# A change to a kernel

A Trainium2 kernel in raw Bass. Each change is traced through the code before it is run; then its result is given, and at the end why.

## The inputs

From the reference program:

~~~python
kernel_name = 'mk_adaln_attn_ffn_d2_seqx_r4_0ed9b6'
~~~

The reference program's inputs, by name, type and shape:

~~~text
x: float32 [4, 512, 512]
fside_BxSxS_0: float32 [4, 512, 512]
cond_512: float32 [4, 128]
L0_cond_w: float32 [512]
L0_cond_u: float32 [512]
L0_attn_Wq: float32 [512, 2048]
L0_attn_Wk: float32 [512, 2048]
L0_attn_Wv: float32 [512, 2048]
L0_attn_Wg: float32 [512, 48]
L0_attn_Wo: float32 [2048, 512]
L0_cond2_w: float32 [512]
L0_cond2_u: float32 [512]
L0_ffn_router_w: float32 [8, 512]
L0_ffn_gate_w: float32 [8, 352, 512]
L0_ffn_up_w: float32 [8, 352, 512]
L0_ffn_down_w: float32 [8, 512, 352]
L1_cond_w: float32 [512]
L1_cond_u: float32 [512]
L1_attn_w_attn: float32 [512, 1536]
L1_attn_b_attn: float32 [1536]
L1_attn_w_proj: float32 [512, 512]
L1_attn_b_proj: float32 [512]
L1_cond2_w: float32 [512]
L1_cond2_u: float32 [512]
L1_ffn_W0: float32 [2048, 512]
L1_ffn_bias0: float32 [2048]
L1_ffn_W1: float32 [512, 2048]
L1_ffn_bias1: float32 [512]
~~~

## The kernel

This version passes the check below. Parts that the changes do not touch are left out, as marked.

~~~python
from contextlib import ExitStack
import numpy as np
import concourse.bass as bass
from concourse import mybir
ALU = mybir.AluOpType
ACT = mybir.ActivationFunctionType
AX = mybir.AxisListType.X
F32 = mybir.dt.float32
F16 = mybir.dt.float16
BF16 = mybir.dt.bfloat16
I32 = mybir.dt.int32
P = 128
B, T, C = 4, 512, 512
CC = C // P
TT = T // P
# ... lines 16 to 22 left out
H0, D0 = 16, 128
NBLK, BLK = 8, 64
WIN = 64
H1, D1 = 16, 32
HPC = P // D1
E, I = 8, 352
# ... lines 29 to 33 left out
WSCALE = 64.0
# ... lines 35 to 47 left out
TILE_SLOT = (0, 1, 3, 2)
# ... lines 49 to 78 left out
class Wkv:
    def __init__(self, k, ctx, name, tiles, slots, raws=1, apart=None, scans=None, decays=None, front=None):
# ... lines 81 to 84 left out
        def sb(n, s):
            return ctx.enter_context(nc.sbuf_tensor(f"{name}_{n}", s, F32))
# ... lines 87 to 121 left out
    def act_log(self, act, u, slot, b, n, stores):
# ... lines 123 to 125 left out
        act.activation(self.nl[slot][:, 1, :], self.backward_sum(u, 0), ACT.Ln,
                       scale=self.constant("omd", b, n)).then_inc(self.s["ln"], 1)
# ... lines 128 to 132 left out
    def pool_ekv(self, pool, tile, u):
        pool.wait_ge(self.s["ek"], u + 1)
        pool.tensor_tensor(self.ekv[:], self.ek[:], self.kt[tile][:], ALU.mult).then_inc(self.s["ekv"], 1)
    def pool_eukv(self, pool, tile, u):
        pool.wait_ge(self.s["euk"], u + 1)
        pool.tensor_tensor(self.eukv[:], self.euk[:], self.kt[tile][:], ALU.mult).then_inc(self.s["eukv"], 1)
# ... lines 139 to 164 left out
    def dve_euk(self, dve, u, b, n):
# ... lines 166 to 168 left out
        dve.tensor_scalar(self.euk[:], self.raw(u)[:], self.constant("eu", b, n), self.constant("cap", b, n),
                          ALU.mult, ALU.min).then_inc(s["euk"], 1)
# ... lines 171 to 181 left out
    def dve_forward_ek(self, dve, u, b, n):
# ... lines 183 to 186 left out
        dve.tensor_tensor_scan(self.forward_sums(u)[:, 0, :], self.decay(b, n), self.ek[:], 0.0,
                               ALU.mult, ALU.add).then_inc(s["scan"], 1)
    def dve_forward_ekv(self, dve, u, b, n):
        s = self.s
        dve.wait_ge(s["ekv"], u + 1)
        dve.tensor_tensor_scan(self.forward_sums(u)[:, 1, :], self.decay(b, n), self.ekv[:], 0.0,
                               ALU.mult, ALU.add).then_inc(s["scan"], 1)
        dve.wait_ge(s["scan"], u * 2 + 2)
        dve.tensor_scalar(self.tail[:], self.forward_sums(u)[:, :, T - 1], self.constant("beyond", b, n), None,
                          ALU.mult).then_inc(s["tail"], 1)
    def dve_backward(self, dve, u, b, n, m):
        s = self.s
        if m == 0:
            dve.wait_ge(s["tail"], u + 1)
            if not (isinstance(u, int) and u == 0):
                dve.wait_ge(s["ln" if self.apart is None else "den"], u)
                dve.wait_ge(s["num"], u)
        dve.tensor_tensor_scan(self.backward_sum(u, m)[:, ::-1], self.decay(b, n, not self.in_front(u)),
                               self.forward_sums(u)[:, m, ::-1], self.tail[:, m:m + 1],
                               ALU.mult, ALU.add).then_inc(s["back"], 1)
# ... lines 207 to 217 left out
def wkv_setup(k):
# ... lines 219 to 222 left out
    with ExitStack() as tmp:
        def sb(n, s):
            return tmp.enter_context(nc.sbuf_tensor("ws_" + n, s, F32))
# ... lines 226 to 231 left out
        with nc.Block() as block:
# ... lines 233 to 238 left out
            def _(act):
# ... lines 240 to 243 left out
                act.activation(dk[:], ew[:], ACT.Exp, scale=-1.0).then_inc(act_step, 1)
# ... lines 245 to 271 left out
class RouterInput:
    def __init__(self, k, ctx):
        def sb(n, s):
            return ctx.enter_context(k.nc.sbuf_tensor(n, s, F32, side="right"))
        k.yr = sb("router_y", [P, B, CC, T])
        k.logits = sb("router_logits", [P, NT, E])
        k.top = sb("router_top", [P, NT, 8])
def layer0_attn(k):
    nc, d = k.nc, k.d
    G = H0 // CC
    HEADS = B * H0
    GROUPS = B * CC
    with ExitStack() as ctx:
        def sb(n, s, dt=F32):
            return ctx.enter_context(nc.sbuf_tensor("a0_" + n, s, dt))
        zeros = sb("zeros", [P, C])
        wraw = k.yr[:, 1].rearrange("p c n -> p (c n)")[:, 0:3 * CC * D0].rearrange(
            "p (m c n) -> p m c n", m=3, c=CC)
        wr = sb("wr", [P, CC, E])
        w16 = sb("w16", [P, 2, 2, 3, CC, D0], F16)
        wo16 = sb("wo16", [P, 2, CC, G, C], F16)
# ... lines 293 to 324 left out
        wo_raw = (acc, k.yr[:, 0])
        banks = ctx.enter_context(nc.psum_tensor("ps0_s", [P, 3, 512], F32))
        ps = [banks[:, i, :] for i in range(3)]
        psq = [ctx.enter_context(nc.psum_tensor(f"ps0_q{i}", [P, 512], F32)) for i in range(2)]
# ... lines 329 to 349 left out
        def cols(t, j, lo=0, hi=None):
            bank, c0 = score_columns0(j)
            hi = P * (j + 1) if hi is None else hi
            return t[bank][:, c0 + lo:c0 + hi] if isinstance(t, list) else t[:, bank, c0 + lo:c0 + hi]
        def win(t, j):
            return cols(t, j, max(0, P * j - WIN))
        def wcols(t, j):
            lo = 0 if j else WIN
            return t[:, j, lo:] if len(t.shape) == 3 else t[:, lo:]
        def window_exp(j):
            return {0: pso[:, 0:P], 3: pso[:, P:P + 3 * BLK], 2: pso[:, P + 3 * BLK:], 1: ewn1[:]}[j]
        def wo_piece(m):
            return wo_raw[min(m // G, 1)][:, m % G, :]
# ... lines 363 to 370 left out
        kept = nc.dram_tensor("wqkv0_split", [H0] + list(w16.shape[:1]) + list(w16.shape[2:]), F16)
# ... lines 372 to 374 left out
        def slot_of(p):
            return p // H0, p // G, p % G
        def has_next(p):
            return p < HEADS - H0
        def output_of(p):
            return p - (G + 2) if p >= G + 2 else None
        def late_piece(p):
            return {2: 8, 3: 9, 4: 10, 5: 11, 8: 12, 9: 13, 10: 14, 11: 15}.get(p)
        LATE = (B - 1) * CC
        OUTPUTS = GROUPS * CC
        def late_of(p):
            m = p - (HEADS - H0)
            return m if 0 <= m < LATE else None
        def late_terms(m):
            if m < LATE:
                return (yf[:], wkv.kt[0][:]) if m % 2 else (wkv.nl[0][:, 0, :], wkv.nl[0][:, 1, :])
            t = (wkv.nl[0], ra, rb, wkv.nl[1])[m - LATE]
# ... lines 392 to 397 stand in the diff
            @block.sync
            def _(sp):
                def weights(h):
                    src = d["wqkv0"][h].rearrange("p k c n -> p k c n")
                    sp.dma_start(wraw[:], src).then_inc(s["wraw"], 16)
                def keep(h):
                    sp.dma_start(kept[h], w16[:, h % 2]).then_inc(s[f"w_kept{h % 2}"], 16)
                def fetch(g):
                    sp.wait_ge(s["vproj"], g - 1)
                    sp.dma_start(w16[:, g % 2], kept[g % H0]).then_inc(s[f"w_ready{g % 2}"], 16)
# ... lines 408 to 439 left out
                def wo_load(c):
                    sp.dma_start(wo_raw[min(c, 1)][:], d["wo"][:, c * G:(c + 1) * G]).then_inc(s[f"wo_raw{min(c, 1)}"], 16)
# ... lines 442 to 448 left out
                sp.dma_start(wr[:], d["router"]).then_inc(s["router"], 16)
# ... lines 450 to 454 left out
                sp.wait_ge(s["wo_lo"], G)
                for co in range(CC):
                    residual(0, co)
                sp.wait_ge(s["wo_lo"], 2 * G)
                wo_load(2)
                for p in range(HEADS):
# ... lines 461 to 463 left out
                    if p + 1 < H0:
                        sp.wait_ge(s[f"w_ready{(p + 1) % 2}"], ready(p + 1))
# ... lines 466 to 468 left out
                    elif p + 1 < HEADS:
                        if p + 1 == H0:
                            for parity in range(2):
                                sp.wait_ge(s[f"w_kept{parity}"], 16 * (H0 // 2))
                        fetch(p + 1)
                    if p == 6:
                        sp.wait_ge(s["wo_lo"], 3 * G)
# ... lines 476 to 481 left out
                    if late_of(p) is not None:
                        if p == HEADS - H0:
                            sp.wait_ge(s["yf"], B * CC)
                            sp.wait_ge(s["ylo"], B * CC)
                            sp.wait_ge(wkv.stored[1], 16 * LATE)
                        late_load(late_of(p))
                sp.wait_ge(s["y"], LATE)
# ... lines 489 to 498 left out
            def _(pool):
# ... lines 500 to 516 left out
                def y_low(b, c):
                    n = b * CC + c
                    pool.wait_ge(s["yhi"], n + 1)
                    pool.tensor_tensor(y16[b % 2][:, 1, c, :], yf[:], y16[b % 2][:, 0, c, :],
                                       ALU.subtract).then_inc(s["ylo"], 1)
                def o_low(g):
                    group, i = divmod(g, G)
                    pool.wait_ge(s["o_hi"], g + 1)
                    pool.tensor_tensor(o16[:, group % 2, 1, i, :], of[:], o16[:, group % 2, 0, i, :],
                                       ALU.subtract).then_inc(s["o_lo"], 1)
                def split(h):
                    pool.wait_ge(s["whi"], h + 1)
                    pool.tensor_tensor(w16[:, h % 2, 1], wraw[:], w16[:, h % 2, 0],
                                       ALU.subtract).then_inc(s[f"w_ready{h % 2}"], 16)
                def wo_low(m):
                    pool.wait_ge(s["wo_hi"], m + 1)
                    pool.tensor_tensor(wo16[:, 1, m // G, m % G, :], wo_piece(m), wo16[:, 0, m // G, m % G, :],
                                       ALU.subtract).then_inc(s["wo_lo"], 1)
                def rope(g, n):
                    out = kk[:, NBLK:] if n else q[:]
                    pool.wait_ge(s["swapped"], g * 2 + n + 1)
                    pool.tensor_tensor(rb[:, n, :], rb[:, n, :], rot[:, 2 * n + 1, :],
                                       ALU.mult).then_inc(s["roped"], 1)
# ... lines 540 to 543 left out
                def qk_low(g):
                    pool.wait_ge(s["q_hi"], g + 1)
                    pool.tensor_tensor(q16[:, g % 2, 1], q[:], q16[:, g % 2, 0], ALU.subtract).then_inc(s["qk_lo"], 1)
                    pool.wait_ge(s["k_hi"], g + 1)
                    pool.tensor_tensor(k16[:, g % 2, 1], kk[:], k16[:, g % 2, 0], ALU.subtract).then_inc(s["qk_lo"], 1)
# ... lines 549 to 551 left out
                pool.tensor_tensor(wg16[:, 1], wg[:], wg16[:, 0], ALU.subtract).then_inc(s["wg_lo"], 1)
                split(0)
                for c in range(1, CC):
                    wkv.pool_prepare(pool, c % 2, c)
                    wo_low(2 * c - 2)
                    y_low(0, c - 1)
                    wo_low(2 * c - 1)
                    if c == 1:
                        split(1)
                y_low(0, CC - 1)
                for m in range(2 * CC - 2, 2 * G):
                    wo_low(m)
                wkv.pool_prepare(pool, 0, next_unit(0))
                for p in range(LAST):
# ... lines 566 to 572 left out
                    if i == 1 and p < HEADS:
                        wkv.pool_prepare(pool, 1, this_unit(it))
                    if i == 3 and p + 1 < HEADS - H0:
                        wkv.pool_prepare(pool, 0, next_unit(it + 1))
                    if 1 <= p <= HEADS:
# ... lines 578 to 587 stand in the diff
                o_low(HEADS - 1)
            @block.scalar
            def _(act):
                def split(h):
# ... lines 592 to 601 stand in the diff
                    act.wait_ge(s["wo64"], m + 1)
                    act.activation(wo16[:, 0, m // G, m % G, :], wo_piece(m), ACT.Copy).then_inc(s["wo_hi"], 1)
                def y_log(n):
                    out = front_sg if n < CC else sg[:]
                    act.wait_ge(s["x_loaded"], n * 16 + 16)
                    if n:
                        act.wait_ge(s["yf"], n)
                    act.activation(out, xc[:], ACT.Exp, scale=-1.0).then_inc(s["sig_step"], 1)
                    act.wait_ge(s["sig_step"], n + 1)
                    act.activation(out, out, ACT.Ln, bias=1.0).then_inc(s["sig"], 1)
                def late_log(m):
                    n = B * CC + m
                    b, c = divmod(m, CC)
                    if m < LATE:
                        act.wait_ge(s["x_loaded"], n * 16 + 16)
                    else:
                        act.wait_ge(s["acc"], OUTPUTS - CC + c + 1)
                    y = k.yr[:, b, c, :]
                    act.activation(y, xc[:] if m < LATE else acc[:, c, :], ACT.Exp,
                                   scale=-1.0).then_inc(s["sig_step"], 1)
                    act.wait_ge(s["sig_step"], n + 1)
                    act.activation(y, y, ACT.Ln, bias=1.0).then_inc(s["sig"], 1)
                def late_invert(m):
                    y = k.yr[:, m // CC, m % CC, :]
                    act.wait_ge(s["lsum"], B * CC + m + 1)
                    act.activation(y, y, ACT.Exp, scale=-1.0).then_inc(s["inv"], 1)
                def y_invert(n):
                    out = front_sg if n < CC else sg[:]
                    act.wait_ge(s["lsum"], n + 1)
                    act.activation(out, out, ACT.Exp, scale=-1.0).then_inc(s["inv"], 1)
                def y_high(b, c):
                    act.wait_ge(s["yf"], b * CC + c + 1)
                    act.activation(y16[b % 2][:, 0, c, :], yf[:], ACT.Copy).then_inc(s["yhi"], 1)
# ... lines 635 to 639 left out
                act.activation(wg[:], wg[:], ACT.Copy, scale=WSCALE).then_inc(s["wg64"], 1)
                act.wait_ge(s["wg64"], 1)
                act.activation(wg16[:, 0], wg[:], ACT.Copy).then_inc(s["wg_hi"], 1)
# ... lines 643 to 654 left out
                def swap(g, n):
                    act.wait_ge(s["cosed"], g * 2 + n + 1)
                    act.activation(rb[0:64, n, :], psq[n][64:P, :], ACT.Copy)
                    act.activation(rb[64:P, n, :], psq[n][0:64, :], ACT.Copy).then_inc(s["swapped"], 1)
                def gates(b):
                    act.wait_ge(s["gates_raw"], b + 1)
                    act.activation(gate_raw[:], psv[:, 0:TT * 3 * H0].rearrange("p (t n) -> p t n", t=TT), ACT.Exp,
                                   scale=-1.0 / WSCALE).then_inc(s["gates_step"], 1)
# ... lines 663 to 665 left out
                    act.activation(gate_raw[:], gate_raw[:], ACT.Exp, scale=-1.0).then_inc(s["gates_sig"], 1)
                def exps(g):
                    for bank, tiles in BANK_TILES0:
# ... lines 669 to 672 left out
                        for j in tiles:
                            n = TILE_SLOT[j]
                            act.activation(cols(ps, j), cols(ps, j), ACT.Exp, bias=nmax[:, 0, j:j + 1],
                                           accum_out=sums[:, 1, n:n + 1]).then_inc(s["expd"], 1)
                            act.activation(window_exp(j), wcols(sw, j), ACT.Exp, bias=nmax[:, 1, j:j + 1],
                                           scale=-1.0, accum_out=sums[:, 2, n:n + 1]).then_inc(s["expd"], 1)
                def take_v(g):
                    act.wait_ge(s["vproj"], g + 1)
                    act.activation(v[:, g % 2].rearrange("p t n -> p (t n)"), psv[:], ACT.Copy,
                                   scale=1.0 / WSCALE).then_inc(s["v_sb"], 1)
                def qk_high(g):
# ... lines 684 to 686 left out
                    act.activation(q16[:, g % 2, 0], q[:], ACT.Copy).then_inc(s["q_hi"], 1)
                    act.wait_ge(s["ksum"], g + 1)
                    act.activation(k16[:, g % 2, 0], kk[:], ACT.Copy).then_inc(s["k_hi"], 1)
                def turn(g):
                    for m in range(3):
                        act.wait_ge(s["turned"], g * 3 + m + 1)
                        w = 256 if m == 2 else 512
                        act.activation(tt_[:, m, 0:w], ps[m][:, 0:w], ACT.Copy).then_inc(s["t_sb"], 1)
                def take_o(g):
                    group, i = divmod(g, G)
# ... lines 697 to 699 left out
                    act.activation(of[:], pso[:], ACT.Copy).then_inc(s["of"], 1)
                    act.wait_ge(s["of"], g + 1)
                    act.activation(o16[:, group % 2, 0, i, :], of[:], ACT.Copy).then_inc(s["o_hi"], 1)
                for p in range(LAST):
# ... lines 704 to 706 left out
                    if p % H0 == 2 and p < HEADS:
# ... lines 708 to 711 left out
                        take_v(p - 1)
                        qk_high(p - 1)
                    if i == 0 and has_next(p):
                        y_log((b + 1) * CC + it % CC)
# ... lines 716 to 721 stand in the diff
                        nb, _, n = next_at(it)
                        wkv.act_log(act, next_unit(it), 0, nb, n, 0)
                    if i == 2 and p + G < HEADS:
                        nb, nc_, _ = this_at(it + 1)
                        wkv.act_load(act, 1, nb, nc_, this_unit(it) + 1)
                    if i == 3 and has_next(p):
                        y_high(b + 1, it % CC)
                    if i == 3 and p < HEADS:
# ... lines 730 to 738 stand in the diff
                        turn(p - 2)
                    if i == 3 and p < HEADS:
                        wkv.act_store(act, this_unit(it), 1, 1, it // CC, it % CC)
                    if p < HEADS:
# ... lines 743 to 761 stand in the diff
                def gates(b):
                    if b:
                        pe.wait_ge(s["acc"], output_of(b * H0 + 1) + 1)
                    else:
                        pe.wait_ge(s["v_sb"], 1)
                    for t in range(TT):
                        at = TILE_SLOT[t] * 48
                        for c in range(CC):
                            for n, (yp, wp) in enumerate(PARTS):
                                mm = pe.matmul(psv[:, at:at + 48], y16[b % 2][:, yp, c, t * P:(t + 1) * P],
                                               wg16[:, wp, c, :], start=c + n == 0, stop=c == CC - 1 and n == 2)
                    mm.then_inc(s["gates_raw"], 1)
                def project(g):
                    b = g // H0
                    if g % H0 == 0:
                        pe.wait_ge(s["ylo"], b * CC + CC)
                    pe.wait_ge(s[f"w_ready{g % 2}"], ready(g))
                    for n in range(2):
                        if g:
                            pe.wait_ge(s["swapped"], (g - 1) * 2 + n + 1)
                        for c in range(CC):
                            for m, (yp, wp) in enumerate(PARTS):
                                mm = pe.matmul(psq[n][:], w16[:, g % 2, wp, n, c, :], y16[b % 2][:, yp, c, :],
                                               start=c + m == 0, stop=c == CC - 1 and m == 2)
                        mm.then_inc(s["qproj"], 1)
                def project_v(g):
                    b = g // H0
                    for t in range(TT):
                        for c in range(CC):
                            for m, (yp, wp) in enumerate(PARTS):
                                mm = pe.matmul(psv[:, t * D0:(t + 1) * D0], y16[b % 2][:, yp, c, t * P:(t + 1) * P],
                                               w16[:, g % 2, wp, 2, c, :], start=c + m == 0, stop=c == CC - 1 and m == 2)
                    mm.then_inc(s["vproj"], 1)
                def scores(g):
                    pe.wait_ge(s["qk_lo"], g * 2 + 2)
                    for bank, tiles in BANK_TILES0:
                        for j in tiles:
                            lead = NBLK if bank else 0
                            for m, (qp, kp) in enumerate(PARTS):
                                pe.matmul(cols(ps, j, -lead), q16[:, g % 2, qp, j * P:(j + 1) * P],
                                          k16[:, g % 2, kp, NBLK - lead:NBLK + P * (j + 1)], start=m == 0, stop=False)
                            mm = pe.matmul(cols(ps, j, P * j), k.ident_b[:], k.causal_b[:],
                                           start=False, stop=True)
                        if bank == 1:
                            for m, (qp, kp) in enumerate(PARTS):
                                mm = pe.matmul(ps[1][:, 0:NBLK], q16[:, g % 2, qp, 3 * P:4 * P], k16[:, g % 2, kp, 0:NBLK],
                                               start=m == 0, stop=m == 2)
                        mm.then_inc(s["scores"], 1)
                def turn(g):
                    for bank, tiles in ((0, (0,)), (1, (1, 3)), (2, (2,))):
                        if bank == 0:
                            pe.wait_ge(s["p"], g * TT + TT)
                        for m in tiles:
                            _, c0 = turned_columns(m)
                            for j in range(m, TT):
                                mm = pe.transpose(ps[bank][:, c0 + (j - m) * P:c0 + (j - m + 1) * P],
# ... lines 818 to 828 left out
                def output(n):
                    group, co = divmod(n, CC)
                    c = group % CC
                    if co == 0:
                        pe.wait_ge(s["o_lo"], group * G + G)
                        if group < CC:
                            pe.wait_ge(s["wo_lo"], group * G + G)
                    if n:
                        pe.wait_ge(s["acc"], n)
                    output_heads(n, 0, G)
                def output_heads(n, lo, hi):
                    group, co = divmod(n, CC)
                    c = group % CC
                    for h in range(lo, hi):
                        for m, (op, wp) in enumerate(PARTS):
                            mm = pe.matmul(out_bank(n), wo16[:, wp, c, h, co * P:(co + 1) * P], o16[:, group % 2, op, h, :],
                                           start=h + m == 0, stop=h == G - 1 and m == 2)
                    if hi == G:
                        mm.then_inc(s["out_ps"], 1)
                def logits(b):
# ... lines 849 to 855 stand in the diff
                for p in range(LAST):
                    b, it, i = slot_of(p)
                    if p % H0 == 2 and p < HEADS:
                        gates(b)
                    if p >= 2:
                        scores(p - 2)
                    if 1 <= p <= HEADS:
                        if output_of(p - 1) is not None:
                            pe.wait_ge(s["acc"], output_of(p - 1) + 1)
                        if p % H0 == 2:
                            pe.wait_ge(s["gates_step"], b * 2 + 1)
                        project_v(p - 1)
                    if p < HEADS:
                        project(p)
# ... lines 870 to 882 stand in the diff
                        turn(p - 2)
                        values(p - 2)
                for n in (OUTPUTS - 3, OUTPUTS - 2):
                    output_heads(n, 0, G - 1)
                pe.wait_ge(s["o_lo"], HEADS)
                for n in (OUTPUTS - 4, OUTPUTS - 3, OUTPUTS - 2):
# ... lines 889 to 895 stand in the diff
                    terms = front_sg if n < CC else sg[:]
                    dve.wait_ge(s["sig"], n + 1)
                    dve.wait_ge(wkv.s["ln"], u + 1)
                    guarded_log(dve, terms, wkv.nl[0][:, 1, :], terms).then_inc(s["lsum"], 1)
                def late_sum(m):
                    y = k.yr[:, m // CC, m % CC, :]
                    dve.wait_ge(s["sig"], B * CC + m + 1)
                    if m < LATE + CC - 1:
                        dve.wait_ge(*late_loaded(m))
                    else:
                        dve.wait_ge(wkv.s["ln"], 2 * GROUPS)
                        dve.wait_ge(wkv.s["num"], 2 * GROUPS)
                    guarded_log(dve, y, late_terms(m)[1], y).then_inc(s["lsum"], 1)
                def late_condition(m):
                    b, c = divmod(m, CC)
                    y = k.yr[:, b, c, :]
                    dve.wait_ge(s["inv"], B * CC + m + 1)
                    conditioned(dve, y, late_terms(m)[0], wkv.constant("fomd", b, c * LAYERS + 1),
                                y).then_inc(s["y"], 1)
# ... lines 915 to 921 stand in the diff
                        dve.max(k.top[:, i, :], k.logits[:, i, :])
                def condition(n):
                    b, c = divmod(n, CC)
                    dve.wait_ge(s["inv"], n + 1)
                    if n:
# ... lines 927 to 947 left out
                def gates(b):
# ... lines 949 to 952 left out
                    dve.tensor_tensor(gate[:, :, 0, :], gate[:, :, 0, :],
                                      seen[:].unsqueeze(1).to_broadcast([P, H0, TT]), ALU.mult).then_inc(s["gates"], 1)
                def rope(g, n):
# ... lines 956 to 958 left out
                    dve.tensor_tensor(ra[:, n, :], psq[n][:], rot[:, 2 * n, :], ALU.mult).then_inc(s["cosed"], 1)
# ... lines 960 to 963 left out
                def softmax(g, between):
                    b, h = divmod(g, H0)
                    c = g * CMP_STEPS
                    products = (None, ps[1][:, 0:2 * NBLK].rearrange("p (t m) -> p t m", t=2),
                                ps[2][:, 0:2 * (P + NBLK)].rearrange("p (t m) -> p t m", t=2)[:, :, 0:NBLK])
                    for bank, tiles in BANK_TILES0:
                        dve.wait_ge(s["scores"], g * 3 + bank + 1)
                        for j in tiles:
                            dve.tensor_reduce(nmax[:, 0, j:j + 1], cols(ps, j), AX, ALU.max, negate=True)
                            i = dve.tensor_tensor_reduce(out=wcols(sw, j), in0=win(ps, j), in1=wcols(wmask, j),
                                                         scale=-1.0, scalar=3.0e38, op0=ALU.add, op1=ALU.min,
                                                         accum_out=nmax[:, 1, j:j + 1])
                        if bank:
                            slots = slice(4 - 2 * bank, 6 - 2 * bank)
                            i = dve.scalar_tensor_tensor(out=sc[:, slots], in0=products[bank], scalar=1.0 / BLK,
                                                         in1=cmask[:, slots], op0=ALU.mult, op1=ALU.add)
# ... lines 980 to 983 left out
                    dve.tensor_tensor(sc2[:], sc[:], cmax.unsqueeze(2).to_broadcast([P, TT, NBLK]),
                                      ALU.subtract).then_inc(s["cmp_step"], 1)
# ... lines 986 to 993 left out
                    dve.tensor_tensor(coef[:], rsum, gate[:, h], ALU.mult).then_inc(s["cmp_step"], 1)
                    dve.wait_ge(s["cmp_step"], c + 5)
                    dve.tensor_tensor(pc[:], ec, coef[:, 0, :].unsqueeze(2).to_broadcast([P, TT, NBLK]),
                                      ALU.mult).then_inc(s["coef"], 1)
                    dve.wait_ge(s["coef"], g + 1)
                    for j in (3, 2, 1, 0):
                        n = TILE_SLOT[j]
                        dve.scalar_tensor_tensor(
                            out=cols(pt, j).rearrange("p (m n) -> p m n", n=BLK),
                            in0=cols(ps, j).rearrange("p (m n) -> p m n", n=BLK), scalar=coef[:, 1, n:n + 1],
                            in1=pc[:, n, 0:2 * (j + 1)].unsqueeze(2).to_broadcast([P, 2 * (j + 1), BLK]),
                            op0=ALU.mult, op1=ALU.add).then_inc(s["p_step"], 1)
                    for n, j in enumerate((3, 2, 1, 0)):
# ... lines 1007 to 1012 stand in the diff
                    dve.wait_ge(acc_loaded[co], 16 * (group // CC + 1))
                    if group % CC:
                        dve.wait_ge(s["acc"], n - CC + 1)
                    dve.scalar_tensor_tensor(out=acc[:, co, :], in0=out_bank(n), scalar=1.0 / WSCALE, in1=acc[:, co, :],
                                             op0=ALU.mult, op1=ALU.add).then_inc(s["acc"], 1)
                for p in range(LAST):
# ... lines 1019 to 1027 left out
                    def between():
                        if 1 <= p <= HEADS:
                            sum_keys(p - 1)
                        if p % H0 == 2 and p < HEADS:
# ... lines 1032 to 1041 left out
                        if i == 3 and p + 1 < HEADS - H0:
                            nb, _, n = next_at(it + 1)
                            wkv.dve_prepare(dve, next_unit(it + 1), nb, n)
                    if p >= 2:
                        softmax(p - 2, between)
                    else:
                        between()
# ... lines 1049 to 1056 stand in the diff
                        condition((b + 1) * CC + it % CC)
                    if late_of(p - 1) is not None:
# ... lines 1059 to 1071 stand in the diff
class ExpertWeights:
    def __init__(self, k, ctx):
        self.gate_up = ctx.enter_context(k.nc.sbuf_tensor("gate_up", [P, E, 2, CC, I], F32))
        self.down = ctx.enter_context(k.nc.sbuf_tensor("down", [P, E, KI, C], F32))
        self.loaded = [k.sem(f"expert_loaded{e}") for e in range(E)]
# ... lines 1077 to 1093 left out
def moe_route(k, w):
    nc, d = k.nc, k.d
    with ExitStack() as ctx:
        def sb(n, s, dt=F32):
            return ctx.enter_context(nc.sbuf_tensor("mr_" + n, s, dt))
        rows = sb("rows", [P, NT, C])
        logits, top = k.logits, k.top
# ... lines 1101 to 1124 left out
        with nc.Block() as block:
# ... lines 1126 to 1151 left out
            def _(act):
                act.preload_act_table_set("natural_log_exp_and_others")
                def take_rows(b):
                    for t in range(TT):
                        act.wait_ge(s["rows_ps"], b * TT + t + 1)
                        act.activation(rows[:, b * TT + t, :], pst[t][:], ACT.Copy).then_inc(s["rows"], 1)
# ... lines 1158 to 1182 left out
            def _(dve):
# ... lines 1184 to 1189 left out
                dve.tensor_tensor(diff[:], top[:, :, 1], top[:, :, 0], ALU.subtract).then_inc(s["math"], 1)
# ... lines 1191 to 1217 left out
def moe_experts(k, w, w1):
    nc, d = k.nc, k.d
    with ExitStack() as ctx:
        def sb(n, s, dt=F32):
            return ctx.enter_context(nc.sbuf_tensor("me_" + n, s, dt))
# ... lines 1223 to 1247 left out
        with nc.Block() as block:
# ... lines 1249 to 1335 left out
            def _(act):
                def take_x(j):
                    act.wait_ge(s["x_ps"], j + 1)
                    act.activation(xT[:, j % 2, :], psx[:], ACT.Copy).then_inc(s["xT"], 1)
                def sigmoid(j):
# ... lines 1341 to 1343 left out
                    act.activation(sg[:], psg[:, 0:I], ACT.Exp, scale=-1.0).then_inc(s["sig_step"], 1)
# ... lines 1345 to 1347 left out
                    act.activation(sg[:], sg[:], ACT.Exp, scale=-1.0).then_inc(s["sig"], 1)
# ... lines 1349 to 1376 left out
            def _(dve):
                dve.memset(a[:], 0.0).then_inc(s["a_pad"], 1)
                dve.wait_ge(s["a_pad"], 1)
                def mul(j):
                    dve.wait_ge(s["sig"], j + 1)
                    dve.tensor_tensor(gs[:], sg[:], psg[:, 0:I], ALU.mult).then_inc(s["gated"], 1)
                    dve.wait_ge(s["gated"], j + 1)
                    dve.wait_ge(s["up"], j + 1)
                    dve.tensor_tensor(a[:, j % 2, 0:I], gs[:], psu[:, 0:I], ALU.mult).then_inc(s["a"], 1)
# ... lines 1386 to 1419 left out
class Layer1Weights:
    KINDS = 3
    def __init__(self, k, ctx):
        self.k = k
        self.w16 = []
        self.s = {n: k.sem("w1_" + n) for n in ("raw", "w64", "whi", "wlo")}
# ... lines 1426 to 1436 left out
    def act_split(self, act, raw, p):
        act.wait_ge(self.s["raw"], p * 16 + 16)
        act.activation(raw[:], raw[:], ACT.Copy, scale=WSCALE).then_inc(self.s["w64"], 1)
        act.wait_ge(self.s["w64"], p + 1)
        act.activation(self.part(p, 0), raw[:], ACT.Copy).then_inc(self.s["whi"], 1)
    def pool_low(self, pool, raw, p):
        pool.wait_ge(self.s["whi"], p + 1)
        pool.tensor_tensor(self.part(p, 1), raw[:], self.part(p, 0), ALU.subtract).then_inc(self.s["wlo"], 1)
# ... lines 1445 to 1454 left out
def layer1_attn(k, w, early):
    nc, d = k.nc, k.d
    with ExitStack() as ctx:
        def sb(n, s, dt=F32):
            return ctx.enter_context(nc.sbuf_tensor("a1_" + n, s, dt))
        for n in range(CC // 2, CC):
            w.add(ctx, n, "left")
        w16 = w.w16
# ... lines 1463 to 1494 left out
        ps = [[ctx.enter_context(nc.psum_tensor(f"ps1_{a}{i}", [P, 512], F32)) for i in range(3)] for a in range(2)]
        pso = ctx.enter_context(nc.psum_tensor("ps1_o", [P, 512], F32))
        psp = ctx.enter_context(nc.psum_tensor("ps1_p", [P, 512], F32))
# ... lines 1498 to 1504 left out
        SCALE = float(np.float32(1.0) / np.sqrt(np.float32(D1)))
# ... lines 1506 to 1519 left out
        def cols(t, j, lo=0, hi=None):
            bank, c0 = score_columns(j)
            hi = P * (j + 1) if hi is None else hi
# ... lines 1523 to 1541 left out
        with nc.Block() as block:
            @block.sync
            def _(sp):
# ... lines 1545 to 1582 left out
                def batch(b, first):
                    for q in range(CC):
# ... lines 1585 to 1600 left out
                        if q == 2 and not final(b):
                            sp.wait_ge(s["vproj"], b * CC + CC)
# ... lines 1603 to 1630 left out
            def _(pool):
                def y_low(c, n):
                    pool.wait_ge(s["yhi"], n + 1)
                    y = y_of(n)
                    pool.tensor_tensor(y[:, 1, c, :], yf_of(n), y[:, 0, c, :], ALU.subtract).then_inc(s["ylo"], 1)
                def v_low(n, q):
                    pool.wait_ge(s["vhi"], n + 1)
                    pool.tensor_tensor(v16[:, q % 2, 1], vf[:], v16[:, q % 2, 0], ALU.subtract).then_inc(s["vlo"], 1)
                def qk_low(n, kind):
                    pool.wait_ge(s["k_hi" if kind else "q_hi"], n + 1)
                    pool.tensor_tensor(qk16[:, kind, 1], qkf[:, kind], qk16[:, kind, 0],
                                       ALU.subtract).then_inc(s["qk_low"], 1)
# ... lines 1643 to 1648 left out
                def wp_low(c):
                    pool.wait_ge(s["wp_hi"], c + 1)
                    pool.tensor_tensor(wp16[:, 1, c], wp_raw, wp16[:, 0, c], ALU.subtract).then_inc(s["wp_lo"], 1)
# ... lines 1652 to 1667 left out
                def batch(b, first):
                    for q in range(CC):
# ... lines 1670 to 1692 left out
                        if final(b):
                            pool.wait_ge(s["f_hi"], q + 1)
                            pool.tensor_tensor(early.w0[:, 1, q], wp_raw, early.w0[:, 0, q],
                                               ALU.subtract).then_inc(s["f_lo"], 1)
# ... lines 1697 to 1708 left out
            def _(act):
                def y_log(n, side):
# ... lines 1711 to 1716 left out
                    act.activation(sg[:, side, :], x, ACT.Exp, scale=-1.0).then_inc(s["sig_step"], 1)
                    act.wait_ge(s["sig_step"], n + 1)
                    act.activation(sg[:, side, :], sg[:, side, :], ACT.Ln, bias=1.0).then_inc(s["sig"], 1)
                def y_invert(n, side):
                    act.wait_ge(s["lsum"], n + 1)
                    act.activation(sg[:, side, :], sg[:, side, :], ACT.Exp, scale=-1.0).then_inc(s["inv"], 1)
                def y_high(c, n):
                    act.wait_ge(s["yf"], n + 1)
                    act.activation(y_of(n)[:, 0, c, :], yf_of(n), ACT.Copy).then_inc(s["yhi"], 1)
                def take_q(n, q):
                    act.wait_ge(s["qproj"], n + 1)
                    act.activation(qkf[:, 0], psp[:], ACT.Identity, bias=bq[:, q:q + 1],
                                   scale=SCALE / WSCALE).then_inc(s["q"], 1)
                    act.wait_ge(s["q"], n + 1)
                    act.activation(qk16[:, 0, 0], qkf[:, 0], ACT.Copy).then_inc(s["q_hi"], 1)
                def take_k(n, q):
                    act.wait_ge(s["kproj"], n + 1)
                    act.activation(qkf[:, 1], psp[:], ACT.Identity, bias=bqk[:, 1, q:q + 1],
                                   scale=1.0 / WSCALE).then_inc(s["k"], 1)
                    act.wait_ge(s["k"], n + 1)
                    act.activation(qk16[:, 1, 0], qkf[:, 1], ACT.Copy).then_inc(s["k_hi"], 1)
                def v_high(n, q):
                    act.wait_ge(s["vf"], n + 1)
                    act.activation(v16[:, q % 2, 0], vf[:], ACT.Copy).then_inc(s["vhi"], 1)
                def ot_high(n, q):
                    act.wait_ge(s["ot_ps"], n + 1)
                    act.activation(ot16[:, 0, q, :], psp[:], ACT.Copy).then_inc(s["ot_hi"], 1)
# ... lines 1744 to 1750 left out
                def turned_high(h, i):
                    for bank, width in ((0, 512), (1, 512), (2, 256)):
                        act.wait_ge(s["turned"], h * 3 + bank + 1)
                        act.activation(t16[:, i % 2, 0, bank, 0:width], ps[i % 2][bank][:, 0:width],
                                       ACT.Copy).then_inc(s["thi"], 1)
# ... lines 1756 to 1768 left out
                def split_piece(p):
                    if p < CC * w.KINDS:
                        w.act_split(act, raw, p)
                    else:
                        c = p - CC * w.KINDS
                        act.wait_ge(s["wp_raw"], c * 16 + 16)
                        act.activation(wp_raw, wp_raw, ACT.Copy, scale=WSCALE).then_inc(s["wp64"], 1)
                        act.wait_ge(s["wp64"], c + 1)
                        act.activation(wp16[:, 0, c], wp_raw, ACT.Copy).then_inc(s["wp_hi"], 1)
                def ff_log(c):
                    act.wait_ge(s["f_x"], c * 32 + 32)
                    act.activation(sg[:, 0, :], xc[:], ACT.Exp, scale=-1.0).then_inc(s["f_step"], 1)
                    act.wait_ge(s["f_step"], c + 1)
                    act.activation(sg[:, 0, :], sg[:, 0, :], ACT.Ln, bias=1.0).then_inc(s["f_sig"], 1)
                def ff_invert(c):
                    act.wait_ge(s["f_lsum"], c + 1)
                    act.activation(sg[:, 0, :], sg[:, 0, :], ACT.Exp, scale=-1.0).then_inc(s["f_inv"], 1)
# ... lines 1786 to 1789 left out
                def ff_split(c):
                    act.wait_ge(s["f_raw"], c * 16 + 16)
                    act.activation(wp_raw, wp_raw, ACT.Copy, scale=WSCALE).then_inc(s["f_64"], 1)
                    act.wait_ge(s["f_64"], c + 1)
                    act.activation(early.w0[:, 0, c], wp_raw, ACT.Copy).then_inc(s["f_hi"], 1)
# ... lines 1795 to 1871 left out
                act.activation(ot16[:, 0, CC - 1, :], psp[:], ACT.Copy).then_inc(s["ot_hi"], 1)
# ... lines 1873 to 1877 left out
            def _(pe):
# ... lines 1879 to 1897 left out
                def project_v(n, q):
# ... lines 1899 to 1906 left out
                    mm.then_inc(s["vproj"], 1)
# ... lines 1908 to 1950 left out
                def output(co, bank=psp):
                    for c in range(CC):
                        for n, (op, wpart) in enumerate(PARTS):
                            mm = pe.matmul(bank[:], wp16[:, wpart, c, co * P:(co + 1) * P], ot16[:, op, c, :],
                                           start=c + n == 0, stop=c == CC - 1 and n == 2)
                    mm.then_inc(s["proj"], 1)
# ... lines 1957 to 2040 left out
            def _(dve):
# ... lines 2042 to 2087 left out
                def output(b, co, bank=psp):
                    dve.wait_ge(s["proj"], b * CC + co + 1)
                    if co == 0:
                        dve.wait_ge(s["biased"], b * 2 + 2)
                    dve.scalar_tensor_tensor(out=x3[:, co, :], in0=bank[:], scalar=1.0 / WSCALE,
                                             in1=x3[:, co, :], op0=ALU.mult, op1=ALU.add).then_inc(s["x3"], 1)
# ... lines 2094 to 2194 left out
def layer1_ffn(k, w, early):
    nc, d = k.nc, k.d
    with ExitStack() as ctx:
        def sb(n, s, dt=F32):
            return ctx.enter_context(nc.sbuf_tensor("f_" + n, s, dt))
# ... lines 2200 to 2235 left out
        with nc.Block() as block:
# ... lines 2237 to 2281 left out
            def _(act):
# ... lines 2283 to 2296 left out
                def logs(b):
                    for c in range(CC):
                        u = (b - FIRST) * CC + c
                        act.wait_ge(wkv.s["den"], u + 1)
                        act.activation(nl[:, c, 1, :], nl[:, c, 1, :], ACT.Ln,
                                       scale=wkv.constant("omd", *unit(u))).then_inc(wkv.s["ln"], 1)
                def gelu(b, n):
                    act.wait_ge(s["hid"], b * NF + n + 1)
                    act.activation(h[:, n, :], psh[n % 4][:], ACT.Gelu, bias=b0[:, n:n + 1],
                                   scale=1.0 / WSCALE).then_inc(s["gelu"], 1)
                def output(b, co):
                    act.wait_ge(s["e_ps"], b * CC + co + 1)
                    if co >= 2 or b:
                        act.wait_ge(s["xo"], b * CC + co - 1)
                    act.activation(e16[:, co % 2, :], pse[co % 2][:], ACT.Identity, bias=b1[:, co:co + 1],
                                   scale=1.0 / WSCALE).then_inc(s["e16"], 1)
# ... lines 2313 to 2327 left out
                act.sem_inc(s["hi"], 1)
# ... lines 2329 to 2414 left out
                dve.sem_inc(s["lo"], 1)
# ... lines 2416 to 2429 left out
def rotation():
# ... lines 2431 to 2435 left out
    scale = np.float32(D0 ** -0.5)
# ... lines 2437 to 2497 left out
~~~

## The check

Each version is built for the chip and then run in the instruction-level simulator with its race detector on. The run must end, and the outputs must be finite and agree with the reference within bounds. A version can fail by a data race, a semaphore race, a deadlock, NaN or inf, wrong values, a read of memory that it has not written, or a refusal by the build. The simulator fills memory that was never written with NaN and refuses most reads of bytes that still belong to an earlier tile.

## Change 1, to the kernel above

~~~diff
--- before.py
+++ after.py
@@ -392,6 +392,8 @@
             return t[:, 0, :], t[:, 1, :]
         def late_loaded(m):
             return (terms_loaded[m % 2], 32 * (m // 2 + 1)) if m < LATE else (terms_loaded[2 + m - LATE], 32)
+        def logits_bank(b):
+            return ps[2] if b == B - 1 else psq[0][:]
         def out_bank(n):
             return {OUTPUTS - 4: psq[1][:], OUTPUTS - 3: ps[0], OUTPUTS - 2: ps[1]}.get(n, psv[:])
         with nc.Block() as block:
@@ -578,10 +580,6 @@
                         qk_low(p - 1)
                     if i == 3 and has_next(p):
                         y_low(b + 1, it % CC)
-                    if 2 <= p + 1 < H0:
-                        split(p + 1)
-                    if late_piece(p) is not None:
-                        wo_low(late_piece(p))
                     if p < HEADS:
                         rope(p, 0)
                         rope(p, 1)
@@ -592,10 +590,15 @@
                     act.wait_ge(s["wraw"], h * 16 + 16)
                     act.activation(wraw[:], wraw[:], ACT.Copy, scale=WSCALE).then_inc(s["w64"], 1)
                     act.wait_ge(s["w64"], h + 1)
-                    if h >= 2:
-                        act.wait_ge(s["vproj"], h - 1)
-                        act.wait_ge(s[f"w_kept{h % 2}"], 16 * (h // 2))
                     act.activation(w16[:, h % 2, 0], wraw[:], ACT.Copy).then_inc(s["whi"], 1)
+                def scaled_high(h):
+                    act.wait_ge(s["wraw"], h * 16 + 16)
+                    act.wait_ge(s["vproj"], h - 1)
+                    act.wait_ge(s[f"w_kept{h % 2}"], 16 * (h // 2))
+                    act.activation(w16[:, h % 2, 0], wraw[:], ACT.Copy, scale=WSCALE).then_inc(s["whi"], 1)
+                def scaled_wo_high(m):
+                    act.wait_ge(s[f"wo_raw{min(m // G, 1)}"], 16 * (m // G))
+                    act.activation(wo16[:, 0, m // G, m % G, :], wo_piece(m), ACT.Copy, scale=WSCALE).then_inc(s["wo_hi"], 1)
                 def wo_high(m):
                     act.wait_ge(s[f"wo_raw{min(m // G, 1)}"], 16 if m < G else 16 * (m // G))
                     act.activation(wo_piece(m), wo_piece(m), ACT.Copy, scale=WSCALE).then_inc(s["wo64"], 1)
@@ -716,6 +719,8 @@
                         if p + G < HEADS - H0:
                             nb, nc_, _ = next_at(it + 1)
                             wkv.act_load(act, 0, nb, nc_, next_unit(it) + 1)
+                    if late_of(p - 2) is not None:
+                        late_invert(late_of(p - 2))
                     if late_of(p - 1) is not None:
                         late_log(late_of(p - 1))
                     if i == 1 and has_next(p):
@@ -730,9 +735,9 @@
                         nb, nc_, n = this_at(it)
                         wkv.act_log(act, this_unit(it), 1, nb, n, it)
                     if 2 <= p + 1 < H0:
-                        split(p + 1)
+                        scaled_high(p + 1)
                     if late_piece(p) is not None:
-                        wo_high(late_piece(p))
+                        scaled_wo_high(late_piece(p))
                     if p < HEADS:
                         swap(p, 0)
                     if p >= 2:
@@ -743,19 +748,18 @@
                         swap(p, 1)
                     if i == 0 and p < HEADS:
                         wkv.act_prepare(act, 1, this_unit(it), it + 3)
-                    if late_of(p - 2) is not None:
-                        late_invert(late_of(p - 2))
                     if i == 1 and has_next(p):
                         y_invert((b + 1) * CC + it % CC)
                     if i == 2 and p + 2 < HEADS - H0:
                         wkv.act_prepare(act, 0, next_unit(it + 1), it + 4)
                 take_o(HEADS - 1)
                 act.wait_ge(s["q_sb"], HEADS * 2)
-                for c in range(CC):
+                for c in range(CC - 1):
                     late_log(LATE + c)
-                    if c:
-                        late_invert(LATE + c - 1)
-                late_invert(LATE + CC - 1)
+                late_invert(LATE)
+                late_log(LATE + CC - 1)
+                for c in range(1, CC):
+                    late_invert(LATE + c)
             @block.tensor
             def _(pe):
                 PARTS = ((0, 0), (0, 1), (1, 0))
@@ -849,7 +853,7 @@
                     pe.wait_ge(s["y"], b * CC + CC)
                     for t in range(TT):
                         for c in range(CC):
-                            mm = pe.matmul(psq[0][:, (b * TT + t) * E:(b * TT + t + 1) * E],
+                            mm = pe.matmul(logits_bank(b)[:, (b * TT + t) * E:(b * TT + t + 1) * E],
                                            k.yr[:, b, c, t * P:(t + 1) * P], wr[:, c, :], start=c == 0, stop=c == CC - 1)
                     mm.then_inc(s["logits_ps"], 1)
                 pe.wait_ge(s["wg_lo"], 1)
@@ -870,13 +874,8 @@
                     if output_of(p) is not None:
                         pe.wait_ge(s["v_sb"], min(p, HEADS))
                         output(output_of(p))
-                    if p == HEADS:
-                        pe.wait_ge(s["router"], 16)
+                    if p == HEADS + 1:
                         pe.wait_ge(s["swapped"], HEADS * 2)
-                        logits(0)
-                        logits(1)
-                    if p == HEADS + 1:
-                        logits(2)
                         pe.wait_ge(s["o_lo"], HEADS - 1)
                         output_heads(OUTPUTS - 4, 0, G - 1)
                     if p >= 2:
@@ -889,7 +888,9 @@
                     output_heads(n, G - 1, G)
                 pe.wait_ge(s["acc"], OUTPUTS - 4)
                 output_heads(OUTPUTS - 1, 0, G)
-                logits(B - 1)
+                pe.wait_ge(s["router"], 16)
+                for b in range(B):
+                    logits(b)
             @block.vector
             def _(dve):
                 def log_sum(n, u):
@@ -915,7 +916,7 @@
                 def take_logits(lo, hi):
                     dve.wait_ge(s["logits_ps"], hi)
                     at = slice(lo * TT, hi * TT)
-                    dve.tensor_copy(k.logits[:, at, :], psq[0][:, lo * TT * E:hi * TT * E].rearrange(
+                    dve.tensor_copy(k.logits[:, at, :], logits_bank(lo)[:, lo * TT * E:hi * TT * E].rearrange(
                         "p (t e) -> p t e", e=E)).then_inc(s["logits"], 1)
                     dve.wait_ge(s["logits"], 1 if lo == 0 else 2)
                     for i in range(lo * TT, hi * TT):
@@ -1007,6 +1008,15 @@
                         dve.wait_ge(s["p_step"], g * TT + n + 1)
                         dve.scalar_tensor_tensor(out=win(pt, j), in0=window_exp(j), scalar=coef[:, 2, TILE_SLOT[j]:TILE_SLOT[j] + 1],
                                                  in1=win(pt, j), op0=ALU.mult, op1=ALU.add).then_inc(s["p"], 1)
+                def scaled_low(h):
+                    dve.wait_ge(s["whi"], h + 1)
+                    dve.scalar_tensor_tensor(out=w16[:, h % 2, 1], in0=wraw[:], scalar=WSCALE, in1=w16[:, h % 2, 0],
+                                             op0=ALU.mult, op1=ALU.subtract).then_inc(s[f"w_ready{h % 2}"], 16)
+                def scaled_wo_low(m):
+                    dve.wait_ge(s["wo_hi"], m + 1)
+                    dve.scalar_tensor_tensor(out=wo16[:, 1, m // G, m % G, :], in0=wo_piece(m), scalar=WSCALE,
+                                             in1=wo16[:, 0, m // G, m % G, :], op0=ALU.mult,
+                                             op1=ALU.subtract).then_inc(s["wo_lo"], 1)
                 def output(n):
                     group, co = divmod(n, CC)
                     dve.wait_ge(s["out_ps"], n + 1)
@@ -1049,8 +1059,12 @@
                     if p < HEADS:
                         rope(p, 0)
                         rope(p, 1)
+                    if 2 <= p + 1 < H0:
+                        scaled_low(p + 1)
                     if output_of(p) is not None:
                         output(output_of(p))
+                    if late_piece(p) is not None:
+                        scaled_wo_low(late_piece(p))
                     if i == 1 and has_next(p):
                         log_sum((b + 1) * CC + it % CC, next_unit(it))
                     if i == 2 and has_next(p):
@@ -1059,13 +1073,17 @@
                         late_sum(late_of(p - 1))
                     if late_of(p - 2) is not None:
                         late_condition(late_of(p - 2))
+                for c in range(CC - 1):
+                    output(OUTPUTS - CC + c)
+                late_sum(LATE)
+                late_sum(LATE + 1)
+                output(OUTPUTS - 1)
+                late_sum(LATE + 2)
+                late_condition(LATE)
+                late_sum(LATE + CC - 1)
+                for c in range(1, CC):
+                    late_condition(LATE + c)
                 take_logits(0, B - 1)
-                for c in range(CC):
-                    output(OUTPUTS - CC + c)
-                    if c:
-                        late_condition(LATE + c - 1)
-                    late_sum(LATE + c)
-                late_condition(LATE + CC - 1)
                 take_logits(B - 1, B)
 EARLY = 4
 EARLY_PIECES = 6
~~~

### Trace

1. The hunks in order.
- `logits_bank(b)`: batch 3 uses PSUM `ps[2]`, batches 0 to 2 use `psq[0]`.
- Pool loses `split(p + 1)` and `wo_low(late_piece(p))`.
- ACT `split` loses its h >= 2 waits. New `scaled_high` and `scaled_wo_high` write the fp16 high parts from unscaled `wraw`/`wo_piece`, incrementing `whi`/`wo_hi`.
- ACT `late_invert(p-2)` moves before `late_log`, and the tail is reordered.
- PE moves all `logits` to the end; the `router` wait goes with them, and the `swapped` wait goes to p = HEADS+1.
- DVE gains `scaled_low` (+16 on `w_ready`) and `scaled_wo_low` (`wo_lo`). Its tail is reordered and `take_logits(0, 3)` comes late.

2. Values. Previously raw*64 was stored in fp32, rounded to fp16, and subtracted on Pool. Now hi = fp16(64*raw) and lo = 64*raw - hi, by `op0=ALU.mult, op1=ALU.subtract`. Multiplying by 64 only moves the exponent, so both parts match. The operand order (in0*scalar) - in1 gives the right sign.

3. Legality. `w16[:, h % 2, 1]` and `wraw` are both [P,3,4,128], contiguous per partition; `wo_piece(m)` and its outputs are [P,512]. All are SBUF, and fp32 with fp16 inputs is converted by the engine. No SBUF is added.

4. Which calls still use the old helpers? Split heads 0 and 1 stay on Pool in the prologue, so the removed waits, guarded by h >= 2, are not needed there. New heads are p+1 = 2..15 at p = 1..14, on both ACT and DVE: 14 each. Late pieces 8..15 also match on both engines, so no count is missing.

5. Can w16 be overwritten while in use? For h = 2, `scaled_high` waits `vproj` >= 1 (head 0 consumed) and `w_kept0` >= 16 (head 0 stored). For h = 15 it waits `vproj` >= 14 and `w_kept1` >= 112. PE issues `project(h-2)` before `project_v(h-2)`, and the Trainium skill's TensorE page states that matmuls complete in program order. The low half is written after `dve.wait_ge(s["whi"], h + 1)`, which inherits both waits.

6. Can `wraw` be reloaded under DVE? Sync waits `w_ready` at `ready(p + 1)`; that increment now comes from DVE on completing its read. The exact reload lines are left out. The increment keeps its size of 16 and its count. On parity 0, Pool increments for head 0 and DVE for head 2; the latter follows `vproj` >= 1, which follows PE's wait for head 0. The two increments are therefore ordered.

7. `wo_lo`: Pool makes 1..8, DVE 9..16. Could DVE's ninth overtake Pool's eighth? Sync waits `wo_lo` >= 2G = 8 before `wo_load(2)`, ACT waits `wo_raw1` >= 32 before piece 8, and DVE waits `wo_hi` >= 9. It cannot. Pieces 8..11 finish at p = 5; sync waits 12 at p = 6 before load 3. Piece 12 at p = 8 waits 48. PE group 2 starts at p = 14 needing 12, and group 3 at p = 18 needing 16, the latter supplied at p = 15.

8. Deadlock inside the loop? At p = 1, DVE does `rope(1,0)`, `rope(1,1)`, then waits `whi` 3. ACT reaches `scaled_high(2)` before `swap(1,0)`, needing `vproj` 1, which PE gives before `project(1)`. Does the second rope half wait on ACT's swap? Even so, that swap needs only `cosed`, given by the first rope, and ACT's `scaled_high` is already past. At p = 14, `scaled_high(15)` needs `vproj` 14, from PE at that trip. PE `project(15)` needs the DVE low part from trip 14, which stands before DVE `output(8)`. At p = 8, DVE issues output 2 before `scaled_wo_low(12)`; PE output 2 needs `wo_lo` 4 only. No printed cycle appears.

9. Moved `late_invert(m)`: at p = m+50 it waits `lsum` >= 17+m, from DVE `late_sum(m)` at trip m+49. That needs `late_log(m)`, ACT trip m+49, and the loaded terms. For m = 0: invert at 50, sum at 49, log at 49. For m = 11: invert and condition at 61, inside the loop. The move waits only on the previous DVE trip.

10. Tail. DVE outputs 60, 61, 62 raise `acc` to 63. ACT logs 12, 13, 14 need `acc` 61, 62, 63 and raise `sig` to 31. DVE sums 12 and 13 need `sig` 29 and 30. `output(63)` needs PE, which waits `acc` >= 60. Sum 14 needs 31. ACT invert 12 needs `lsum` 29; condition 12 needs `inv` 29. Log 15 needs `acc` 64, sum 15 needs `sig` 32, then inverts 13..15 need `lsum` 30..32 and conditions follow. Everything is produced earlier. Term buffers 12..14 have their own `terms_loaded` waits at 32; the loads' guards after `sp.wait_ge(s["y"], LATE)` are left out, but `y` reaches 12 at trip 61.

11. PE tail: logits 0..2 need `y` 12, logits 3 needs `y` 16, reached before DVE's `take_logits(0, 3)`. DVE does not block on logits before conditioning, so no cycle forms.

12. Is `psq[0]` free? PE waits `swapped` >= 128 at p = 65, and each swap follows `cosed`, covering ACT and DVE reads. The same wait still guards `output_heads(OUTPUTS - 4, ...)` into `psq[1]`. Removing it at p = 64 exposes nothing there: that output uses `psv`.

13. Is `ps[2]` free? Its last transpose is read by ACT in `turn(63)`, ahead of `take_o(63)`. PE waits `o_lo` >= HEADS, downstream of `o_hi` from that take. DVE's score reads precede `p`, which PE waited for. Outputs 61 and 62 use `ps[0]` and `ps[1]`.

14. Could a DVE logits read collide with PE? `take_logits(0, 3)` reads `psq[0]` after `logits_ps` 3, when the only later PE writes are to `ps[2]`. That separate bank prevents a collision. The last take waits 4 and reads columns 96..127 of `ps[2]`, exactly those written with (12+t)*8. `start` clears bits only, and earlier closed groups are not accumulated again.

15. `yr` reuse: `late_log(0)` writes `yr[:,0,0]` at p = 49. DVE's last raw read was at p = 15, far upstream through `cosed` and other DVE increments that ACT waits for.

16. No fault follows from the printed lines. The riskiest new access is batch 3's matmul into `ps[2]`, closed by `pe.wait_ge(s["o_lo"], HEADS)`; next is DVE's read of `wraw`, closed by the sync wait on `w_ready`. The hidden sync guards leave some doubt. The forecast is a pass.

Verdict before the run: it passes the check (chance of passing: 87 in 100).

### Result

The version passed the check. It also gave the right result on a Trainium2 chip.

## Why change 1 passed

A near version failed with a data race:

~~~text
PsumBankConflict: PSUM bank conflict (core 0): DVE READ(ps0_q0) and the earlier PE WRITE(ps0_q0) both use PSUM bank 3, partitions 0-31, and nothing orders them: the earlier instruction is PE instruction #7737 and engine DVE is only synchronized with PE instructions through #7728.
Prior Instruction I-13489 :  PE Matmult out=[dt.float32@ps0_q0_set+112:[[512, 128], [1, 8]]] in=[dt.float32@a0_wr_set:[[32, 128], [1, 8]], dt.float32@router_y_set+6400:[[8192, 128], [1, 128]]] start_tensor_calc=True stop_tensor_calc=False tile_size=(128, 128) tile_position=(0, 0) 
[cut]
~~~

From that version to this one:

~~~diff
--- before.py
+++ after.py
@@ -393,4 +393,6 @@
         def late_loaded(m):
             return (terms_loaded[m % 2], 32 * (m // 2 + 1)) if m < LATE else (terms_loaded[2 + m - LATE], 32)
+        def logits_bank(b):
+            return ps[2] if b == B - 1 else psq[0][:]
         def out_bank(n):
             return {OUTPUTS - 4: psq[1][:], OUTPUTS - 3: ps[0], OUTPUTS - 2: ps[1]}.get(n, psv[:])
@@ -852,5 +854,5 @@
                     for t in range(TT):
                         for c in range(CC):
-                            mm = pe.matmul(psq[0][:, (b * TT + t) * E:(b * TT + t + 1) * E],
+                            mm = pe.matmul(logits_bank(b)[:, (b * TT + t) * E:(b * TT + t + 1) * E],
                                            k.yr[:, b, c, t * P:(t + 1) * P], wr[:, c, :], start=c == 0, stop=c == CC - 1)
                     mm.then_inc(s["logits_ps"], 1)
@@ -915,5 +917,5 @@
                     dve.wait_ge(s["logits_ps"], hi)
                     at = slice(lo * TT, hi * TT)
-                    dve.tensor_copy(k.logits[:, at, :], psq[0][:, lo * TT * E:hi * TT * E].rearrange(
+                    dve.tensor_copy(k.logits[:, at, :], logits_bank(lo)[:, lo * TT * E:hi * TT * E].rearrange(
                         "p (t e) -> p t e", e=E)).then_inc(s["logits"], 1)
                     dve.wait_ge(s["logits"], 1 if lo == 0 else 2)
~~~

The easiest place to break is the tail. DVE issues `take_logits(0, B - 1)`, which waits only for `logits_ps` to reach 3, while PE runs on into `logits(3)` once `y` is 16. `return ps[2] if b == B - 1 else psq[0][:]` keeps that read and those writes in different banks.

The near version used `psq[0]` for both. Its message names a PE write at `ps0_q0_set+112`, and (3*4 + 2)*8 = 112. The stationary operand offset 6400 is 3*2048 + 256. Both give batch 3, t = 2, c = 0, the ninth matmul of `logits(3)`. DVE is ordered only through #7728, and #7737 is nine later, so #7728 is likely the last matmul of `logits(2)`. The columns are disjoint, but the rule in the PSUM page of the Trainium skill and in the message is by bank and quadrant.

`ps[2]` is free by then. Outputs 61 and 62 use `ps[0]` and `ps[1]`. PE's `pe.wait_ge(s["o_lo"], HEADS)` follows ACT's last `take_o`, which ACT issues after its last copy out of `ps[2]`. The later DVE read of `ps[2]` waits for `logits_ps` 4, after PE's final write.

The trace in hindsight. The forecast was right. Step 14 decided it: the read of batches 0 to 2 and the writes of batch 3 use separate banks, and step 13 shows `ps[2]` is free.

Step 7 is false at "the latter supplied at p = 15": `late_piece` maps 11 to piece 15, so `wo_lo` gets its sixteenth increment at p = 11.

Step 15 is false at "DVE's last raw read was at p = 15": `k.yr[:, 0]` is `wo_raw[1]`, last read by DVE at p = 11; the last `wraw` read, of head 15, is at p = 14. Both errors leave more margin and alter no conclusion.

Steps 6 and 10 rested on left-out sync guards for the raw reloads and the term loads. The passing run settles those doubts for the checker, and the chip gave the right result.

To carry over. When matmuls are moved so that a later group can run while another engine still reads an earlier group's results, compare the semaphore value the reader waits for with the last write to that PSUM bank and quadrant, not with its own columns. If later writes remain, check that they go to another bank or quadrant whose earlier readers have finished, or that they wait for the read.
